# A change to a kernel

A Trainium2 kernel in raw Bass. Each change is traced through the code before it is run; then its result is given, and at the end why.

## The inputs

From the reference program:

~~~python
kernel_name = 'mk_vit_tower_d2_tok_img768_r4_fd49d6'
~~~

The reference program's inputs, by name, type and shape:

~~~text
x: float32 [8, 3, 64, 64]
L0_tok_W0: float32 [64, 48]
L0_tok_b0: float32 [64]
L0_tok_W1: float32 [64, 192]
L0_tok_b1: float32 [64]
L0_tok_W2: float32 [64, 768]
L0_tok_b2: float32 [64]
L0_tok_Wf: float32 [192, 192]
L0_tok_bf: float32 [192]
L0_tok_idx0: int32 [4096]
L0_tok_idx1: int32 [1024]
L0_tok_idx2: int32 [256]
L0_attn_w_in: float32 [576, 192]
L0_attn_w_out: float32 [192, 192]
L0_ffn_router_w: float32 [8, 192]
L0_ffn_w1: float32 [8, 192, 768]
L0_ffn_w2: float32 [8, 768, 192]
L1_attn_W_attn: float32 [192, 576]
L1_attn_b_attn: float32 [576]
L1_attn_P_q: float32 [192, 96]
L1_attn_P_k: float32 [192, 96]
L1_attn_P_v: float32 [192, 96]
L1_attn_W_back: float32 [96, 192]
L1_attn_W_proj: float32 [192, 192]
L1_attn_b_proj: float32 [192]
L1_ffn_Wr: float32 [8, 192]
L1_ffn_W1: float32 [8, 768, 192]
L1_ffn_b1: float32 [8, 768]
L1_ffn_W2: float32 [8, 192, 768]
L1_ffn_b2: float32 [8, 192]
L1_ffn_sW1: float32 [768, 192]
L1_ffn_sb1: float32 [768]
L1_ffn_sW2: float32 [192, 768]
L1_ffn_sb2: float32 [192]
~~~

## The kernel

This version passes the check below. Parts that the changes do not touch are left out, as marked.

~~~python
import concourse.bass as bass
import numpy as np
from concourse import mybir
from contextlib import ExitStack
F32 = mybir.dt.float32
BF16 = mybir.dt.bfloat16
F16 = mybir.dt.float16
I32 = mybir.dt.int32
U32 = mybir.dt.uint32
U8 = mybir.dt.uint8
ALU = mybir.AluOpType
ACT = mybir.ActivationFunctionType
AX = mybir.AxisListType
B, CH, IMG = 8, 3, 64
S, D = 256, 192
T = B * S
P = 128
# ... lines 18 to 20 left out
EMB = 64
H = 12
# ... lines 23 to 25 left out
E, FF = 8, 768
# ... lines 27 to 31 left out
PADDED = 3
AHEAD = 8
class Chain:
    def __init__(self, eng, sem, turn=None, each=0):
        self.eng, self.sem, self.n, self.turn, self.each = eng, sem, 0, turn, each
    def link(self, ins):
        self.n += 1
        ins.then_inc(self.sem, 1)
        self.eng.wait_ge(self.sem, self.n if self.turn is None else self.turn * self.each + self.n)
    def end(self):
        assert self.n == self.each
class Core:
    def __init__(self, nc, ctx):
        self.nc, self.ctx, self.sems, self.kept, self.done = nc, ctx, [], [], []
        self.h = self.sb("h", [P, NT, D], F32)
        self.ident = self.sb("ident", [P, P], F32)
        self.ident16 = self.sb("ident16", [P, P], F16)
        self.identb = self.sb("identb", [P, P], BF16)
        self.stats = self.sb("stats", [P, NT, 6], F32)
        self.scale = self.sb("scale", [P, 6], F32)
# ... lines 52 to 54 left out
    def sb(self, name, shape, dt=F32, ctx=None, side="left"):
        return (ctx or self.ctx).enter_context(self.nc.sbuf_tensor(name, shape, dt, side=side))
    def ps(self, name, shape, dt=F32, ctx=None):
        return (ctx or self.ctx).enter_context(self.nc.psum_tensor(name, shape, dt))
    def sem(self, name):
        self.sems.append(self.nc.alloc_semaphore(name))
        return self.sems[-1]
    def lasting(self, name):
        self.kept.append(self.nc.alloc_semaphore(name))
# ... lines 64 to 71 left out
    def reuse_semaphores(self, last=False):
# ... lines 73 to 77 left out
MATRICES = ("m0_w1", "m0_w2", "m1_w1", "m1_w2", "sh_w1", "sh_w2")
class Weigher:
    def __init__(self, c, a, tag, first, last, ctx, buffers=3, stage=None, places=None, pieces=None, early=0, shared=0):
        self.c, self.a, self.first, self.last = c, a, first, last
# ... lines 82 to 92 left out
        rows, width = src.shape
        return self.places[self.place[n]][0:rows, 0:width], src, self.c.peaks[0:rows, m, e:e + 1]
    def load(self, sp, first=0, last=None):
# ... lines 96 to 104 left out
        src, _, out = self.piece(n)
# ... lines 106 to 108 left out
        src, _, out = self.piece(n)
        self.wait_staged(dve, n)
        self.c.nc.vector.tensor_reduce(out, src, AX.X, ALU.max, apply_absolute_value=True)\
# ... lines 112 to 114 left out
        rows, width = self.a[MATRICES[m]].shape[1:]
# ... lines 116 to 124 left out
        src, _, out = self.in_turn(i, q)
        dve.wait_ge(self.staged[q], i * 16 + 16)
        self.c.nc.vector.tensor_reduce(out, src, AX.X, ALU.max, apply_absolute_value=True)\
# ... lines 128 to 140 left out
        scale, unscale = self.c.scale[:, m], self.c.unscale[:, m]
# ... lines 142 to 148 left out
    COUNT = 2 * E
# ... lines 150 to 163 left out
        self.high, self.low, self.framed, self.differed, self.lowered = (
            c.lasting(f"m0_{n}") for n in ("high", "low", "framed", "differed", "lowered"))
# ... lines 166 to 177 left out
        before = [m for m in range(n) if self.PLACE[m] == self.PLACE[n]]
# ... lines 179 to 189 left out
        src, hi, lo, scale = self.piece(n)
        act.wait_ge(self.staged[self.PLACE[n]], 16 * self.PLACE[0:n + 1].count(self.PLACE[n]))
        act.activation(hi, src, ACT.Identity, scale=scale).then_inc(self.high, 1)
    def difference(self, pe, n, banks):
        src, hi, lo, scale = self.piece(n)
# ... lines 195 to 205 left out
        src, hi, lo, scale = self.piece(n)
# ... lines 207 to 210 left out
        src, hi, lo, scale = self.piece(n)
# ... lines 212 to 221 left out
        self.top = c.sb("a0_top", [P, 8], F32, ctx)
# ... lines 223 to 246 left out
def embed(c, a, scratch, out, proj, xnT, vf, views, scale_of, weigher):
    nc = c.nc
    XS = 4096.0
    EACH = 6
    xn, xs, qk, raw, pad, magic, early, rest = views
    st, sc, top, peak, col, wi = c.stats, proj.sc, proj.top, proj.peak, proj.col, proj.wi
# ... lines 253 to 259 left out
        r0 = rest[:, T + pixels:T + pixels + 2 * B * EMB].rearrange("p (a b f) -> p a b f", a=2, b=B)
        views_of, at = [], 0
        for parts, outer, inner in ((P, 8, B * 12), (P, 2, B * 48), (P, B, 8 * 12), (P, B, 2 * 48), (DC, 2, B * 64),
                                    (DC, B, P)):
# ... lines 264 to 292 left out
        turned, kept, summed, shifted, planted, mixed, zkept, hkept, fused, measured = (
            c.sem(n) for n in ("tok_turned", "tok_kept", "tok_summed", "tok_shifted", "tok_planted", "tok_mixed",
                               "tok_zkept", "tok_hkept", "tok_fused", "tok_measured"))
        folded, wkept, sown, bkept, zset, crossed, widened, raised = (
            c.sem(f"tok_{n}") for n in ("folded", "wkept", "sown", "bkept", "zset", "crossed", "widened", "raised"))
        lower, upper = c.sem("tok_lower"), c.sem("tok_upper")
        chain = c.sem("tok_chain")
# ... lines 300 to 307 left out
        tiles = c.h[:].rearrange("p (b a) d -> p a b d", a=2)
# ... lines 309 to 752 left out
def attention0(c, a, scratch, out, proj, pieces, held):
    nc = c.nc
    RMAX, RABS = bass.bass_isa.ReduceOp.max, bass.bass_isa.ReduceOp.absmax
    sc, top, peak, room, wout, col = proj.sc, proj.top, proj.peak, proj.room, proj.wout, proj.col
    with ExitStack() as s:
# ... lines 758 to 771 left out
        with ExitStack() as s1:
# ... lines 773 to 780 left out
            qk = spare[0:DC, ends[2]:ends[3]].rearrange("p (m t) -> p m t", m=4)
            qki = spare[0:DC, ends[3]:ends[4]].bitcast(BF16).rearrange("p (m t) -> p m t", m=4)
            raw = spare[:, ends[4]:ends[5]].rearrange("p (a g u) -> p a g u", a=2, g=6)
# ... lines 784 to 800 left out
            NR, COUNT, LAST = 6, B * H * 2, 8
# ... lines 802 to 806 left out
            lg, rc, parts, rows, sel = (once[:, places[n]:places[n + 1]] for n in range(5))
            lg = lg.rearrange("p (b h t) -> p b h t", b=B, h=H)
            parts = parts.bitcast(BF16).rearrange("p (b w t) -> p b w t", b=B, t=2)
            rows = rows.bitcast(BF16).rearrange("r (b q) -> r b q", b=B)
            sel = sel.bitcast(BF16).rearrange("r (h q) -> r h q", h=HALFS)
            with ExitStack() as s2:
# ... lines 813 to 815 left out
                fold = c.sb("a0_fold", [P, 2, 8, P], F16, s2)
                pp = c.ps("a0_pp", [P, 2, 4, 2 * S], F32, s2)
                def score(pe, n, k, padded=None):
                    g, img = n % 3, k % B
                    if img < PADDED:
                        if img and padded:
                            pe.wait_ge(padded, 2 * img)
                        for qt in range(2):
                            for j in range(4):
                                r0, t0 = 32 * j, img * S
# ... lines 826 to 839 left out
                scored, read, chain, peaked, reduced, xrounded, lifted, padded, rounded, stored = (
                    c.sem(f"a0m_{n}") for n in ("scored", "read", "chain", "peaked", "reduced", "xrounded", "lifted",
                                                "padded", "rounded", "stored"))
                scored_again = c.sem("a0s_scored")
                with nc.Block(no_gpsimd_drain=True) as block:
# ... lines 845 to 873 left out
                    def _(act):
                        def pad_image(img):
                            t0 = img * S
# ... lines 877 to 884 left out
                        def round_image(img):
                            t0 = img * S
# ... lines 887 to 1043 left out
            with ExitStack() as s2:
# ... lines 1045 to 1049 left out
                copied = c.sem("a0c_copied")
# ... lines 1051 to 1061 left out
                with nc.Block(no_gpsimd_drain=True) as block:
# ... lines 1063 to 1068 left out
                    def _(pe):
                        def shift(i, n):
# ... lines 1071 to 1073 left out
                            for k in range(2):
                                r0 = k * (P // 2)
# ... lines 1076 to 1133 left out
                    def _(dve):
# ... lines 1135 to 1143 left out
                        def fetch(i, par):
                            v.tensor_copy(vnow[:, par], vi[:, bass.ds(i * 4 + 2 * par, 2), :]).then_inc(copied, 1)
# ... lines 1146 to 1176 left out
            with ExitStack() as s2:
# ... lines 1178 to 1192 left out
                pb = c.ps("a0_pb", [P, 2, 1024], BF16, s2)
# ... lines 1194 to 1396 left out
def experts(c, a, scratch, layer, total_d, prepared=None, following=None, back=None, pieces=None):
    nc = c.nc
    L = f"m{layer}"
    HEAD, TAIL, ROW = P, D - P, 2 * D
# ... lines 1401 to 1403 left out
    XS, GATE = 4096.0, float(2 ** 14)
    PRODUCTS = ((0, 0), (0, 1), (1, 0))
    SHARE_HIGH, SHARE_LOW = 3276.0, 0.2 * GATE - 3276.0
    NV, PARTS = 4, 3
    xn_d = scratch["xn"]
    W = 2 * FF
    with ExitStack() as s:
# ... lines 1411 to 1426 left out
        with ExitStack() as s1:
            stage = None if layer else c.sb(f"{L}_stage", [P, W], F32, s1)
            early = c.sb(f"{L}_early", [P, 2, NT * D], F32, s1)
            xn = early[:, 0].rearrange("p (t d) -> p t d", t=NT)
# ... lines 1431 to 1448 left out
            both = c.sb(f"{L}_both", [P, NT + 1, E], BF16, s1)
            ex = c.sb(f"{L}_ex", [P, NT, E], F32, s1)
            den = c.sb(f"{L}_den", [P, NT], F32, s1)
            halves = c.sb(f"{L}_halves", [P, E], F32, s1)
# ... lines 1453 to 1517 left out
            with nc.Block(no_gpsimd_drain=True) as block:
# ... lines 1519 to 1636 left out
                def _(act):
                    act.wait_ge(spread, 1)
                    act.activation(sd[:], rs[:], ACT.Sqrt).then_inc(rooted, 1)
                    def highs(*ns):
# ... lines 1641 to 1711 left out
                def _(dve):
# ... lines 1713 to 1789 left out
                    def mark(z, at, by):
                        shape = [P, NT, COLS]
                        rows = slice(z * NT, (z + 1) * NT)
# ... lines 1793 to 1913 left out
        with ExitStack() as s1:
# ... lines 1915 to 1922 left out
            lowered, downed, stored = ((c.sem(f"{L}f_{n}0"), c.sem(f"{L}f_{n}1"))
# ... lines 1924 to 1935 left out
            with nc.Block(no_gpsimd_drain=True) as block:
# ... lines 1937 to 2111 left out
                def _(dve):
                    v = nc.vector
                    def rows(i, u):
# ... lines 2115 to 2120 left out
                    def hidden(i, u):
                        w = 2 * P if large(i, u) else P
                        for n in range(3):
                            third = slice(n * 2 * w, (n + 1) * 2 * w)
# ... lines 2125 to 2156 left out
class Shared:
    XS = 4096.0
# ... lines 2159 to 2161 left out
    FIRST = ((0, 4), (0, 5), (0, 6), (0, 7), (0, 8), (0, 9), (1, 0), (0, 10), (0, 11), (0, 12), (1, 1), (1, 2),
# ... lines 2163 to 2166 left out
    def __init__(self, c, a, early, pu, xT, b2, ones, ctx):
# ... lines 2168 to 2179 left out
        self.py = c.ps("sh_py", [P, 2, 512], F32, ctx)
        self.loaded = [c.sem(f"sh_loaded{i}") for i in range(4)]
        (self.whigh, self.wlow, self.united, self.split, self.placed, self.upped, self.acted, self.hhigh, self.hlow,
         self.downed, self.added) = (
            c.sem(f"sh_{n}") for n in ("whigh", "wlow", "united", "split", "placed", "upped", "acted", "hhigh", "hlow",
# ... lines 2185 to 2194 left out
    def place_biases(self, sp):
        sp.wait_ge(self.split, 8)
# ... lines 2197 to 2200 left out
    def prepare(self, pool, router):
        c, g = self.c, self.nc.gpsimd
        units = Chain(pool, self.united).link
# ... lines 2204 to 2214 left out
        parts = Chain(pool, self.split).link
        bias, mine, own, scale = self.bb[:, 0:D], self.bb[:, D:D + 1], self.bb[:, D + 1:D + 2], self.bb[:, D + 2:]
# ... lines 2217 to 2224 left out
        src, dst, scale = self.matrices[i]
# ... lines 2226 to 2228 left out
        src, dst, scale = self.matrices[i]
# ... lines 2230 to 2271 left out
    def high(self, act, m):
        n, q = m // FC, m % FC
        act.wait_ge(self.acted, m + 1)
        if n == 1 and q == 0:
            act.wait_ge(self.wlow, 2)
        if n >= 3 and q == 0:
            act.wait_ge(self.downed, 4 * (n - 2))
        act.activation(self.hT[n % 3][:, 0, q, :], self.pu[:, m % 4, :], ACT.Identity, scale=self.hidden_scale)\
           .then_inc(self.hhigh, 1)
    def low(self, dve, m):
        n, q = m // FC, m % FC
        dve.wait_ge(self.hhigh, m + 1)
        self.nc.vector.scalar_tensor_tensor(self.hT[n % 3][:, 1, q, :], self.pu[:, m % 4, :], self.hidden_scale,
                                            self.hT[n % 3][:, 0, q, :], ALU.mult, ALU.subtract).then_inc(self.hlow, 1)
# ... lines 2286 to 2290 left out
class Halves:
    WIDTH = (2 * FF, FC * D)
    COUNT, FRONT, RAW, PARTS = 2 * E, 7, 4, 3
    def __init__(self, c, a, scratch, ctx):
        self.c, self.a, self.scratch = c, a, scratch
        self.raw = c.sb("hv_raw", [P, self.RAW, 2 * FF], F32, ctx)
        self.parts = c.sb("hv_parts", [P, self.PARTS, 2, 2 * FF], F16, ctx)
        self.fetched = [c.sem(f"hv_fetched{i}") for i in range(self.RAW)]
        self.put = [c.sem(f"hv_put{i}") for i in range(self.PARTS)]
        self.highs, self.scaled, self.lowered = (c.sem(f"hv_{n}") for n in ("highs", "scaled", "lowered"))
    def tiles(self, n):
        w = self.WIDTH[n % 2]
        return (self.raw[:, n % self.RAW, 0:w], self.parts[:, n % self.PARTS, :, 0:w],
                self.c.scale[:, 2 + n % 2:3 + n % 2])
    def fetch(self, sp, n):
        if n >= self.COUNT:
            return
        if n >= self.RAW:
            sp.wait_ge(self.lowered, n - self.RAW + 1)
        sp.dma_start(self.tiles(n)[0], self.a["m1_w2" if n % 2 else "m1_w1"][n // 2])\
          .then_inc(self.fetched[n % self.RAW], 16)
    def high(self, act, n):
        raw, parts, scale = self.tiles(n)
        act.wait_ge(self.fetched[n % self.RAW], 16 * (n // self.RAW + 1))
        if n >= self.PARTS:
            self.wait_put(act, n - self.PARTS)
        act.activation(parts[:, 0, :], raw, ACT.Identity, scale=scale).then_inc(self.highs, 1)
    def scale(self, act, n):
        raw, parts, scale = self.tiles(n)
        act.wait_ge(self.highs, n + 1)
        act.activation(raw, raw, ACT.Identity, scale=scale).then_inc(self.scaled, 1)
    def low(self, pool, n):
# ... lines 2323 to 2328 stand in the diff
                     self.tiles(n)[1]).then_inc(self.put[n % self.PARTS], 16)
    def wait_put(self, eng, n):
        eng.wait_ge(self.put[n % self.PARTS], 16 * (n // self.PARTS + 1))
class Folded:
    PARTS = 3
    KS = PARTS * HD1
    def __init__(self, c, a, ctx):
        self.c, self.a = c, a
        self.wa = c.sb("a1_wa", [DC, 2, 3, D + 1], F32, ctx)
        self.pm = c.sb("a1_pm", [DC, 2, 3, DK], F32, ctx)
        self.wb = c.sb("a1_wb", [DC, 2, DK], F32, ctx)
# ... lines 2340 to 2346 stand in the diff
        self.top = c.sb("a1_top", [P, 3], F32, ctx)
        wsc = c.sb("a1_wsc", [P, 4], F32, ctx)
        self.wscale, self.wunscale, self.vscale, self.sscale = (wsc[:, i:i + 1] for i in range(4))
    COUNT = 16 * 7
    def signals(self):
        (self.loaded, self.cleared, self.folded, self.wpeaked, self.wreduced, self.wscaled, self.wfolded, self.whigh,
         self.wlow, self.copied, self.chain) = (
            self.c.sem(f"a1f_{n}") for n in ("loaded", "cleared", "folded", "peaked", "reduced", "scaled", "back",
                                             "high", "low", "copied", "chain"))
    def load(self, sp):
        a = self.a
        for dst, name in ((self.wa, "wa"), (self.pm, "pm"), (self.wb, "wb"), (self.wp, "wp"), (self.rowc, "rowc"),
                          (self.mask, "mask")):
            sp.dma_start(dst[:], a[name]).then_inc(self.loaded, 16)
        sp.dma_start(self.wo[DK:DK + 1, :], a["bproj"]).then_inc(self.loaded, 16)
    def copies(self, part, m):
        rows = DC + m
        src = self.wc1[0:rows, part, m, 0:2 * DK].rearrange("p (h d) -> p h d", h=2 * H)
        return src.unsqueeze(2).to_broadcast([rows, 2 * H, self.PARTS, HD1])
    def triple(self, part, m):
        return self.wch[0:DC + m, part, m, :, :, 0:self.KS].rearrange("p r h (c d) -> p (r h) c d", c=self.PARTS)
    def clear(self, pool):
        pool.memset(self.wch, 0.0).then_inc(self.cleared, 1)
    def fold(self, pe, pq):
        pe.wait_ge(self.loaded, self.COUNT)
        for m in range(2):
# ... lines 2373 to 2378 left out
            last.then_inc(self.folded, 1)
# ... lines 2380 to 2382 left out
        last.then_inc(self.folded, 1)
    def high(self, act, pq):
        act.wait_ge(self.folded, 3)
        act.activation(self.wo[0:DK, :], pq[0:DK, 2, 0:D], ACT.Copy).then_inc(self.wfolded, 1)
        act.wait_ge(self.wscaled, 1)
        for m in range(2):
            act.activation(self.wc1[0:DC + m, 0, m, :], pq[0:DC + m, m, 0:3 * DK], ACT.Identity,
                           scale=self.wscale[0:DC + m]).then_inc(self.whigh, 1)
        act.wait_ge(self.cleared, 1)
        for m in range(2):
            act.wait_ge(self.whigh, m + 1)
            act.activation(self.triple(0, m), self.copies(0, m), ACT.Copy).then_inc(self.copied, 1)
        act.wait_ge(self.wfolded, 1)
        act.wait_ge(self.copied, 4)
# ... lines 2397 to 2400 left out
    def low(self, dve, pq):
        v = self.c.nc.vector
        link = Chain(dve, self.chain).link
        wscale, wunscale = self.wscale, self.wunscale
        link(v.memset(self.top[:], 0.0))
        for m in range(2):
            dve.wait_ge(self.folded, m + 1)
            last = v.tensor_reduce(self.top[0:DC + m, m:m + 1], pq[0:DC + m, m, 0:3 * DK], AX.X, ALU.max,
                                   apply_absolute_value=True)
        link(last)
        v.tensor_reduce(self.top[:, 2:3], self.top[:, 0:2], AX.X, ALU.max).then_inc(self.wpeaked, 1)
        dve.wait_ge(self.wreduced, 1)
        link(v.tensor_scalar(wscale, wscale, 2.0 ** -40, None, ALU.max))
        link(v.tensor_scalar(wunscale.bitcast(I32), wscale.bitcast(I32), 0x7F800000, None, ALU.bitwise_and))
        link(v.tensor_scalar(wunscale, wunscale, 2.0 ** -14, None, ALU.mult))
        v.reciprocal(wscale, wunscale).then_inc(self.wscaled, 1)
        dve.wait_ge(self.wscaled, 1)
        v.tensor_scalar(self.vscale, wunscale, 1.0 / 4096.0, None, ALU.mult)
        v.tensor_scalar(self.sscale, wunscale, wunscale, 2.0 ** 20 / float(HD1) ** 0.5, ALU.mult, ALU.mult)
        link(v.tensor_scalar(self.mask[:], self.mask[:], wscale, wscale, ALU.mult, ALU.mult))
        for m in range(2):
            dve.wait_ge(self.whigh, m + 1)
            v.scalar_tensor_tensor(self.wc1[0:DC + m, 1, m, :], pq[0:DC + m, m, 0:3 * DK], wscale[0:DC + m],
                                   self.wc1[0:DC + m, 0, m, :], ALU.mult, ALU.subtract).then_inc(self.wlow, 1)
        dve.wait_ge(self.cleared, 1)
        for m in range(2):
            dve.wait_ge(self.wlow, m + 1)
            v.tensor_copy(self.triple(1, m), self.copies(1, m)).then_inc(self.copied, 1)
        dve.wait_ge(self.copied, 4)
def attention1(c, a, scratch, weights, back):
    nc = c.nc
    PARTS = 3
    KS = PARTS * HD1
    VW = HD1 + 1
    COLS = 4 * 32
    XS, DOWN, ROW = 4096.0, 2.0 ** -22, float(2 ** 15)
    PRODUCTS = ((0, 0), (0, 1), (1, 0))
    GROUPS = H // 4
    wo, rowc, mask, wch, wc1 = weights.wo, weights.rowc, weights.mask, weights.wch, weights.wc1
    vscale, sscale = weights.vscale, weights.sscale
    with ExitStack() as s:
        vv = c.sb("a1_vv", [P, NT, GROUPS * (COLS + VW)], F32, s)
        cx = c.sb("a1_cx", [P, NT, H, HD1], F32, s)
        halves = Halves(c, a, scratch, s)
# ... lines 2445 to 2450 left out
        with ExitStack() as s1:
            qs = c.sb("a1_qs", [P, GROUPS, T], F16, s1)
            ks = c.sb("a1_ks", [P, GROUPS, T], F16, s1)
            with ExitStack() as s2:
# ... lines 2455 to 2458 left out
                xn = c.sb("a1_xn", [P, NT, D], F32, s2)
# ... lines 2460 to 2473 left out
                with nc.Block(no_gpsimd_drain=True) as block:
# ... lines 2475 to 2552 left out
                    def _(act):
# ... lines 2554 to 2557 left out
                        def x_high(g):
                            act.wait_ge(turned, g + 1)
# ... lines 2560 to 2562 left out
                        def take(i, z0=0, z1=EACH):
                            for z in range(z0, z1):
                                n = i * EACH + z
                                act.wait_ge(multiplied, n + 1)
                                if z < 2 * GROUPS:
                                    r, u = z // GROUPS, scores_before(n)
                                    if u >= 3:
                                        act.wait_ge(kept, u - 2)
# ... lines 2571 to 2604 left out
                    def _(dve):
                        v = nc.vector
                        link = Chain(dve, chain).link
                        def measure(q):
                            quarter = range(4 * q, 4 * q + 4)
# ... lines 2610 to 2618 left out
                        def norm(q):
                            dve.wait_ge(rooted, q + 1)
                            link(v.reciprocal(rs[:, 4 * q:4 * q + 4], sd[:, 4 * q:4 * q + 4]))
                            for t in range(4 * q, 4 * q + 4):
                                v.tensor_scalar(xn[:, t, :], c.h[:, t, :], mv[:, t, 0:1], rs[:, t:t + 1],
                                                ALU.subtract, ALU.mult).then_inc(normed, 1)
# ... lines 2625 to 2630 left out
                        def take(i, z0=0, z1=2 * GROUPS):
                            for z in range(z0, z1):
# ... lines 2633 to 2635 left out
                                v.scalar_tensor_tensor((qs, ks)[r][:, g, i * 512:(i + 1) * 512], pq[:, n % 4, :],
                                                       DOWN, him[:, u % 3, :], ALU.mult, ALU.subtract)\
                                 .then_inc(kept, 1)
# ... lines 2639 to 2659 left out
                        for n in range(2):
                            weigher.weigh(dve, n)
                        take(3)
                        weigher.offer(dve)
# ... lines 2664 to 2672 stand in the diff
                sent = (c.sem("a1r_sent0"), c.sem("a1r_sent1"))
                moved = c.sem("a1r_moved")
                def put_rows(sp, part):
                    t0, t1 = (img * S for img in SPANS[part])
                    sp.dma_start(rows_d[:, t0:t1], rows[:, t0:t1]).then_inc(moved, 16)
                def take_rows(sp, part):
# ... lines 2679 to 2751 stand in the diff
                                        r0, at0 = 32 * hh, img * S
                                        nc.tensor.matmul(pa[:, j, hh, qt * P:(1 + 2 * qt) * P],
# ... lines 2754 to 2798 stand in the diff
                UNITS = H // HG
                e = c.sb("a1_e", [P, 4, HG, 3 * P], F32, s2)
                flat = c.sb("a1_flat", [P, 2, S], F32, s2)
                inv = c.sb("a1_inv", [P, 2, 2, 4, GROUPS], F32, s2)
                pb = c.ps("a1_pb", [P, 2, HG, 512], F32, s2)
                pc = c.ps("a1_pc", [P, 2, 2, S], F32, s2)
                scored, mixed, copied, turned, inverted, taken = (
                    c.sem(f"a1c_{n}") for n in ("scored", "mixed", "copied", "turned", "inverted", "taken"))
                raised = (c.sem("a1c_raised0"), c.sem("a1c_raised1"))
                with nc.Block(no_gpsimd_drain=True) as block:
                    @block.sync
# ... lines 2810 to 2815 stand in the diff
                            j, img = n % 2, n // UNITS
                            at0 = img * S
                            if n % UNITS == 0 and img in (0, LATE):
                                pe.wait_ge(sent[0 if img == 0 else 1], 16 * 4)
                            pe.wait_ge(raised[j], n // 2)
                            for kt in range(2):
                                for hh in range(HG):
# ... lines 2823 to 2838 stand in the diff
                            pe.wait_ge(raised[n % 2], n // 2 + 1)
                            if n % UNITS == 0 and img >= 2:
                                pe.wait_ge(taken, 2 * (img - 1))
                            for kt in range(2):
                                for hh in range(HG):
                                    h = HG * (n % UNITS) + hh
                                    r0 = 32 * (h % 4)
                                    last = nc.tensor.matmul(pc[r0:r0 + 32, img % 2, 0, kt * P:S],
                                                            columns_of(2 * img + kt, h),
                                                            e[:, n % 4, hh, 2 * kt * P:(2 + kt) * P],
                                                            start=(kt == 0 and h < 4), stop=(kt == 1 and h >= H - 4))
                            last.then_inc(mixed, 1)
                        def turn_context(img):
                            pe.wait_ge(copied, img + 1)
# ... lines 2853 to 2855 left out
                            last.then_inc(turned, 1)
                        score(0)
                        score(1)
                        for n in range(UNITS * B):
# ... lines 2860 to 2866 stand in the diff
                    def _(act):
                        scale = act.alloc_register("a1_scale")
                        act.reg_load(scale, sscale[0:1, :].bitcast(I32))
                        for n in range(UNITS * B):
                            act.wait_ge(scored, n + 1)
                            if n >= 4:
                                act.wait_ge(mixed, n - 3)
                            act.activation(e[:, n % 4], pb[:, n % 2, :, 0:3 * P], ACT.Exp, scale=scale)\
                               .then_inc(raised[n % 2], 1)
# ... lines 2876 to 2885 stand in the diff
                            for t in range(2):
                                last = v.reciprocal(inv[:, j, t], rows_of[:, t, :, :, HD1])
                            last.then_inc(inverted, 1)
                            dve.wait_ge(inverted, img + 1)
                            for t in range(2):
                                v.tensor_tensor(cx[:, 2 * img + t].rearrange("p (u j) d -> p j u d", j=4),
                                                rows_of[:, t, :, :, 0:HD1],
                                                inv[:, j, t].unsqueeze(3).to_broadcast([P, 4, GROUPS, HD1]),
                                                ALU.mult).then_inc(taken, 1)
                        dve.wait_ge(taken, 2 * B)
        with ExitStack() as s1:
# ... lines 2897 to 2899 left out
            turned, kept, multiplied, added, oneset, measured = (
                c.sem(f"a1o_{n}") for n in ("turned", "kept", "multiplied", "added", "oneset", "measured"))
            c.retire()
            with nc.Block(no_gpsimd_drain=True) as block:
                @block.tensor
                def _(pe):
                    for g in range(4):
# ... lines 2907 to 2910 left out
                        last.then_inc(turned, 1)
                    pe.wait_ge(oneset, 1)
                    for t in range(NT):
                        pe.wait_ge(kept, t // 4 + 1)
# ... lines 2915 to 2919 left out
                def _(act):
                    for g in range(4):
                        act.wait_ge(turned, g + 1)
                        act.activation(cT[0:DK, g * 512:(g + 1) * 512], pt[0:DK, g, :], ACT.Copy).then_inc(kept, 1)
# ... lines 2924 to 2937 left out
def program(nc, a, out, scratch):
    with ExitStack() as ctx:
        c = Core(nc, ctx)
        split = ExitStack()
# ... lines 2942 to 2954 left out
        c.reuse_semaphores(last=True)
def interpolation(n_in, n_out):
    pos = np.clip((np.arange(n_out, dtype=np.float32) + np.float32(0.5)) * np.float32(n_in / n_out)
                  - np.float32(0.5), 0, n_in - 1).astype(np.float32)
    low = np.floor(pos).astype(np.int32)
    high = np.minimum(low + 1, n_in - 1)
# ... lines 2961 to 2965 left out
def layout(i):
    bfloat16 = np.dtype("bfloat16")
# ... lines 2968 to 3004 left out
    shared = (np.arange(E + 1) == E).astype(np.float32)
# ... lines 3006 to 3010 left out
    cols = 2 * big + small
    firsts = np.concatenate([np.arange(big), big + np.arange(small) // 2])
    seconds = np.concatenate([np.full(big, 99), small - 1 - np.arange(small)])
    f["iota"] = np.broadcast_to(np.stack([firsts, seconds]).astype(np.float32), (P, 2, big + small))
    f["empty"] = (T + np.arange(P)[:, None] + P * (np.arange(cols) % 2)).astype(np.float32)
    f["iota16"] = np.broadcast_to(np.arange(P), (P, P)).astype(np.float16)
    f["numbers"] = np.broadcast_to(np.arange(P)[None, :, None], (P, P, 2 * NT)).astype(np.float16).reshape(P, P * 2 * NT)
    f["names"] = (np.tile(np.arange(NT) * P, 2)[None] + np.arange(P)[:, None] - T // 2).astype(np.float16)
    f["tri"] = np.triu(np.ones((P, P)), 1).astype(bfloat16)
    f["one"] = np.ones((P, P), bfloat16)
    wa = np.concatenate([i["L1_attn_W_attn"], i["L1_attn_b_attn"][None]], 0)
    f["wa"] = wa.T.reshape(3, 2, DC, D + 1).transpose(2, 1, 0, 3)
    pm = np.stack([i["L1_attn_P_q"], i["L1_attn_P_k"], i["L1_attn_P_v"]], 1)
    f["pm"] = pm.reshape(2, DC, 3, DK).transpose(1, 0, 2, 3)
    f["wb"] = i["L1_attn_W_back"].T.reshape(2, DC, DK).transpose(1, 0, 2)
# ... lines 3026 to 3033 stand in the diff
    rowc[:, 1] = (row // HD1 == 1) * 2.0 ** -22
    rowc[:, 3] = (row // HD1 == 3) * -(2.0 ** 15)
# ... lines 3036 to 3042 stand in the diff
    from concourse.bass_utils import run_bass_kernel_spmd as run
    nc = bacc.Bacc("TRN2", target_bir_lowering=False, num_devices=1)
    arrays = {f"in_{k}": v for k, v in layout({k: np.asarray(v) for k, v in inputs.items()}).items()}
    a = {k[3:]: nc.dram_tensor(k, v.shape, mybir.dt.from_np(v.dtype), kind="ExternalInput").ap()
         for k, v in arrays.items()}
    scratch = {k: nc.dram_tensor(f"{k}_d", shape, dt).ap() for k, (shape, dt) in SCRATCH.items()}
# ... lines 3049 to 3052 left out
~~~

## The check

Each version is built for the chip and then run in the instruction-level simulator with its race detector on. The run must end, and the outputs must be finite and agree with the reference within bounds. A version can fail by a data race, a semaphore race, a deadlock, NaN or inf, wrong values, a read of memory that it has not written, or a refusal by the build. The simulator fills memory that was never written with NaN and refuses most reads of bytes that still belong to an earlier tile. The race detector takes semaphore waits and drains, with what follows from them, as order. Queue order serves between TensorE's matmuls and transposes, except in the row-tile case below; on another engine it does not order a compute instruction's write after an earlier compute instruction's read, whatever the distance. It also counts as data races, when nothing orders them, two engines on one PSUM bank and 32-partition quadrant, reads included; two matmuls from different row tiles of one tiling mode into one bank and quadrant; and two Pool instructions in which different Q7 cores both read or both write the same 16 partitions, the cores being counted from each operand's start partition. A wait on an engine's compute instruction covers its earlier compute instructions. Most reads of SBUF or PSUM bytes last written under another tensor's name are refused, padding included.

## Change 1, to the kernel above

~~~diff
--- before.py
+++ after.py
@@ -2323,6 +2323,14 @@
         raw, parts, scale = self.tiles(n)
         pool.wait_ge(self.scaled, n + 1)
         self.c.nc.gpsimd.tensor_tensor(parts[:, 1, :], raw, parts[:, 0, :], ALU.subtract).then_inc(self.lowered, 1)
+    def split(self, dve, n):
+        raw, parts, scale = self.tiles(n)
+        dve.wait_ge(self.fetched[n % self.RAW], 16 * (n // self.RAW + 1))
+        self.wait_put(dve, n - self.PARTS)
+        self.c.nc.vector.tensor_scalar(parts[:, 0, :], raw, scale, None, ALU.mult).then_inc(self.highs, 1)
+        dve.wait_ge(self.highs, n + 1)
+        self.c.nc.vector.scalar_tensor_tensor(parts[:, 1, :], raw, scale, parts[:, 0, :], ALU.mult, ALU.subtract)\
+            .then_inc(self.lowered, 1)
     def store(self, sp, n):
         sp.wait_ge(self.lowered, n + 1)
         sp.dma_start(self.scratch["w2h" if n % 2 else "w1h"][n // 2].rearrange("p (r w) -> p r w", r=2),
@@ -2340,7 +2348,7 @@
         self.wp = c.sb("a1_wp", [DC, 2, D], F32, ctx)
         self.wo = c.sb("a1_wo", [DK + 1, D], F32, ctx)
         self.rowc = c.sb("a1_rowc", [P, 4], F32, ctx)
-        self.mask = c.sb("a1_mask", [P, 5, P], BF16, ctx)
+        self.mask = c.sb("a1_mask", [P, 2, 4, P], BF16, ctx)
         self.room = c.sb("a1_room", [P, 8 * H * 32 + 12 * DK], F16, ctx)
         self.wch = self.room[0:DC + 1, 0:8 * H * 32].rearrange("p (w k r h d) -> p w k r h d", w=2, k=2, r=2, h=H)
         self.wc1 = self.room[0:DC + 1, 8 * H * 32:].rearrange("p (w k d) -> p w k d", w=2, k=2)
@@ -2664,9 +2672,8 @@
                         weigher.scales(dve, link)
                         dve.wait_ge(kept, 8 * GROUPS)
             with ExitStack() as s2:
-                neg = c.sb("a1_neg", [P, B, 2, H], F32, s2)
-                parts = c.sb("a1_parts", [P, B, 2, 4, PARTS, GROUPS], F16, s2)
-                rows = c.sb("a1_rows", [PARTS * H, T], F16, s2)
+                parts = c.sb("a1_parts", [P, B, 2, 4, GROUPS], F16, s2)
+                rows = c.sb("a1_rows", [H, T], F16, s2)
                 rows_d = scratch["rows"]
                 LATE = 5
                 SPANS = ((0, LATE), (LATE, B))
@@ -2679,73 +2686,57 @@
                     t0, t1 = (img * S for img in SPANS[part])
                     sp.wait_ge(moved, 16 * (part + 1))
                     for j in range(4):
-                        n = j * PARTS * GROUPS
-                        sp.dma_start(qs[32 * j + KS:32 * j + KS + PARTS, :, t0:t1],
-                                     rows_d[n:n + PARTS * GROUPS, t0:t1].rearrange("(r g) t -> r g t", r=PARTS))\
+                        sp.dma_start(qs[32 * j + KS:32 * j + KS + 1, :, t0:t1],
+                                     rows_d[j * GROUPS:(j + 1) * GROUPS, t0:t1].unsqueeze(0))\
                           .then_inc(sent[part], 16)
                 def diagonal(bank):
                     return bank.rearrange("p (x c) -> p x c", c=S)[:, :, 0:P]
-                masks = mask[:, 0:1, :].to_broadcast([P, 2, P])
+                def forbid(bank, r0, major, b):
+                    rows32, cols = slice(r0, r0 + 32), slice(32 * b, 32 * (b + 1))
+                    return nc.tensor.matmul(diagonal(bank)[:, :, cols], mask[rows32, major, b, :],
+                                            c.identb[rows32, rows32].unsqueeze(1).to_broadcast([32, 2, 32]),
+                                            start=False, stop=(b == 3))
                 with ExitStack() as s3:
+                    low = c.sb("a1_low", [P, 2, 2, 4, 3 * P], F16, s3)
+                    fold = c.sb("a1_fold", [P, 2, 2, 4, 2, P // 2], F16, s3)
                     pa = c.ps("a1_pa", [P, 2, 4, 512], F32, s3)
-                    scored, chain, split, turned, kept, pchain, warm = (
-                        c.sem(f"a1m_{n}") for n in ("scored", "chain", "split", "turned", "kept", "pchain", "warm"))
-                    read = (c.sem("a1m_read0"), c.sem("a1m_read1"))
-                    LAST = [GROUPS * img1 - 1 for _, img1 in SPANS]
-                    HOMES = (1 - LAST[0] % 2, 0)
+                    scored, copied, folded, found, turned, kept, warm = (
+                        c.sem(f"a1m_{n}") for n in ("scored", "copied", "folded", "found", "turned", "kept", "warm"))
+                    ALL = GROUPS * B
+                    FIRST, AFTER = GROUPS * LATE, GROUPS * LATE + 5
+                    HOMES = (AFTER + 1) % 2, ALL % 2
                     def bank(part):
                         img0, img1 = SPANS[part]
-                        return pa[0:PARTS * H, HOMES[part]].rearrange("r a b -> r (a b)").bitcast(F16)[
-                            :, 0:(img1 - img0) * S]
+                        return pa[0:H, HOMES[part]].rearrange("r a b -> r (a b)").bitcast(F16)[:, 0:(img1 - img0) * S]
                     with nc.Block(no_gpsimd_drain=True) as block:
-                        def split_maxima(eng, g, link, part):
-                            img0, img1 = SPANS[part]
-                            n = LAST[part]
-                            eng.wait_ge(read[n % 2], n // 2 + 1)
-                            eng.wait_ge(read[(n - 1) % 2], (n - 1) // 2 + 1)
-                            top = neg[:, img0:img1].rearrange("p b t (g j) -> p (b t) g j", j=4)
-                            def third(r):
-                                return parts[:, img0:img1, :, :, r, :].rearrange("p b t j g -> p (b t) g j")
-                            link(g.tensor_scalar(neg[:, img0:img1], neg[:, img0:img1], 1.0 / ROW, None, ALU.mult))
-                            for r in range(2):
-                                link(g.tensor_copy(third(r), top))
-                                link(g.tensor_tensor(top, top, third(r), ALU.subtract))
-                            g.tensor_copy(third(2), top).then_inc(split, 1)
                         @block.sync
                         def _(sp):
-                            for n in range(Halves.FRONT - 1, Halves.COUNT):
-                                halves.store(sp, n)
-                                halves.fetch(sp, n + 4)
-                                if n == Halves.COUNT - 4:
-                                    sp.wait_ge(kept, 1)
-                                    put_rows(sp, 0)
-                                if n == Halves.COUNT - 3:
-                                    take_rows(sp, 0)
+                            halves.store(sp, Halves.FRONT - 1)
+                            halves.fetch(sp, Halves.FRONT + 3)
+                            sp.wait_ge(kept, 1)
+                            put_rows(sp, 0)
+                            take_rows(sp, 0)
                         @block.scalar
                         def _(act):
-                            for n in range(Halves.FRONT, Halves.COUNT):
-                                halves.high(act, n)
-                                halves.scale(act, n)
-                                if n == Halves.COUNT - 4:
-                                    t0, t1 = (img * S for img in SPANS[0])
-                                    act.wait_ge(turned, 1)
-                                    act.activation(rows[:, t0:t1], bank(0), ACT.Copy).then_inc(kept, 1)
-                            act.wait_ge(kept, 2)
-                            act.activation(parts[0:1, 0, 0, 0, 0, 0:1], neg[0:1, 0, 0, 0:1], ACT.Exp)\
-                               .then_inc(warm, 1)
+                            for n in range(ALL):
+                                act.wait_ge(scored, n + 1)
+                                if n >= 4:
+                                    act.wait_ge(folded, 3 * (n // 2 - 2) + 2)
+                                act.activation(low[:, n // 2 % 2, n % 2], pa[:, n % 2, :, 0:3 * P], ACT.Copy,
+                                               scale=1.0 / ROW).then_inc(copied, 1)
+                            act.wait_ge(found, 1)
+                            act.activation(low[0:1, 0, 0, 0, 0:1], parts[0:1, 0, 0, 0, 0:1], ACT.Exp).then_inc(warm, 1)
                             act.wait_ge(warm, 1)
                         @block.gpsimd
                         def _(pool):
-                            for n in range(Halves.FRONT - 1, Halves.COUNT):
-                                if n == Halves.COUNT - 5:
-                                    split_maxima(pool, nc.gpsimd, Chain(pool, pchain).link, 0)
-                                halves.low(pool, n)
+                            halves.low(pool, Halves.FRONT - 1)
                         @block.tensor
                         def _(pe):
                             def score(n):
                                 j, img, g = n % 2, n // GROUPS, n % GROUPS
-                                pe.wait_ge(read[j], n // 2)
-                                if n == LAST[0] + 5:
+                                if n >= 2:
+                                    pe.wait_ge(copied, n - 1)
+                                if n == AFTER + 1:
                                     pe.wait_ge(kept, 1)
                                 for qt in range(2):
                                     for hh in range(4):
@@ -2754,45 +2745,65 @@
                                                          qs[r0:r0 + KS, g, at0 + qt * P:at0 + (qt + 1) * P],
                                                          ks[r0:r0 + KS, g, at0:at0 + P * (qt + 1)],
                                                          start=(qt == 0), stop=False)
-                                for hh in range(4):
-                                    last = nc.tensor.matmul(diagonal(pa[:, j, hh]), c.identb[:], masks,
-                                                            start=False, stop=True)
+                                for b in range(4):
+                                    for hh in range(4):
+                                        last = forbid(pa[:, j, hh], 32 * hh, 0, b)
                                 last.then_inc(scored, 1)
-                            def turn_maxima(part):
+                            def turn_maxima(part, units):
                                 img0, img1 = SPANS[part]
-                                pe.wait_ge(split, part + 1)
-                                if part == 0:
-                                    pe.wait_ge(read[HOMES[0]], (LAST[0] + 3) // 2 + 1)
+                                pe.wait_ge(found, GROUPS * img1)
+                                pe.wait_ge(copied, units)
                                 for k, t in enumerate(range(2 * img0, 2 * img1)):
                                     last = nc.tensor.transpose(
                                         bank(part)[:, k * P:(k + 1) * P],
-                                        parts[:, t // 2, t % 2].rearrange("p j r g -> p (j r g)"), c.ident16[:])
+                                        parts[:, t // 2, t % 2].rearrange("p j g -> p (j g)"), c.ident16[:])
                                 last.then_inc(turned, 1)
-                            for n in range(GROUPS * B):
+                            for n in range(ALL):
                                 score(n)
-                                if n == LAST[0] + 4:
-                                    turn_maxima(0)
-                            turn_maxima(1)
+                                if n == AFTER:
+                                    turn_maxima(0, AFTER)
+                            turn_maxima(1, ALL)
                         @block.vector
                         def _(dve):
                             v = nc.vector
-                            link = Chain(dve, chain).link
+                            def narrow(p):
+                                dve.wait_ge(copied, 2 * p + 2)
+                                both = low[:, p % 2]
+                                v.tensor_tensor(both[:, :, :, P:2 * P], both[:, :, :, P:2 * P],
+                                                both[:, :, :, 2 * P:3 * P], ALU.max).then_inc(folded, 1)
+                            def halve(p):
+                                dve.wait_ge(folded, 3 * p + 1)
+                                both = low[:, p % 2, :, :, 0:2 * P].rearrange("p u h (t c) -> p (u h) t c", t=2)
+                                v.tensor_tensor(fold[:, p % 2].rearrange("p u h t c -> p (u h) t c"),
+                                                both[:, :, :, 0:P // 2], both[:, :, :, P // 2:P], ALU.max)\
+                                 .then_inc(folded, 1)
+                            def quarter(p):
+                                dve.wait_ge(folded, 3 * p + 2)
+                                both = fold[:, p % 2].rearrange("p u h t c -> p (u h t) c")
+                                v.tensor_tensor(both[:, :, 0:P // 4], both[:, :, 0:P // 4], both[:, :, P // 4:P // 2],
+                                                ALU.max).then_inc(folded, 1)
                             def maxima(n):
-                                j, img, g = n % 2, n // GROUPS, n % GROUPS
-                                dve.wait_ge(scored, n + 1)
-                                for qt in range(2):
-                                    last = v.tensor_reduce(
-                                        neg[:, img, qt, 4 * g:4 * g + 4], pa[:, j, :, qt * P:(1 + 2 * qt) * P],
-                                        AX.X, ALU.max, negate=True)
-                                last.then_inc(read[j], 1)
+                                p, img, g = n // 2, n // GROUPS, n % GROUPS
+                                dve.wait_ge(folded, 3 * p + 3)
+                                v.tensor_reduce(parts[:, img, :, :, g],
+                                                fold[:, p % 2, n % 2, :, :, 0:P // 4].rearrange("p h t c -> p t h c"),
+                                                AX.X, ALU.max, negate=True).then_inc(found, 1)
                             def keep_maxima(part):
                                 t0, t1 = (img * S for img in SPANS[part])
                                 dve.wait_ge(turned, part + 1)
                                 v.tensor_copy(rows[:, t0:t1], bank(part)).then_inc(kept, 1)
-                            for n in range(GROUPS * B):
-                                maxima(n)
-                            dve.wait_ge(split, 1)
-                            split_maxima(dve, v, link, 1)
+                            for p in range(ALL // 2):
+                                narrow(p)
+                                if p >= 1:
+                                    maxima(2 * p - 2)
+                                halve(p)
+                                if p >= 1:
+                                    maxima(2 * p - 1)
+                                quarter(p)
+                                if p == AFTER // 2:
+                                    keep_maxima(0)
+                            maxima(ALL - 2)
+                            maxima(ALL - 1)
                             keep_maxima(1)
                             dve.wait_ge(kept, 2)
                 HG = 3
@@ -2810,6 +2821,9 @@
                     def _(sp):
                         put_rows(sp, 1)
                         take_rows(sp, 1)
+                        for n in range(Halves.FRONT, Halves.COUNT):
+                            halves.store(sp, n)
+                            halves.fetch(sp, n + 4)
                     @block.tensor
                     def _(pe):
                         def score(n):
@@ -2823,16 +2837,12 @@
                                     h = HG * (n % UNITS) + hh
                                     r0, g = 32 * (h % 4), h // 4
                                     nc.tensor.matmul(pb[:, j, hh, 2 * kt * P:(2 + kt) * P],
-                                                     ks[r0:r0 + KS + PARTS, g, at0 + kt * P:at0 + (kt + 1) * P],
-                                                     qs[r0:r0 + KS + PARTS, g, at0 + kt * P:at0 + S],
+                                                     ks[r0:r0 + KS + 1, g, at0 + kt * P:at0 + (kt + 1) * P],
+                                                     qs[r0:r0 + KS + 1, g, at0 + kt * P:at0 + S],
                                                      start=(kt == 0), stop=False)
                             for b in range(4):
                                 for hh in range(HG):
-                                    r0 = 32 * ((HG * (n % UNITS) + hh) % 4)
-                                    last = nc.tensor.matmul(
-                                        diagonal(pb[:, j, hh])[:, :, 32 * b:32 * (b + 1)], mask[r0:r0 + 32, 1 + b, :],
-                                        c.identb[r0:r0 + 32, r0:r0 + 32].unsqueeze(1).to_broadcast([32, 2, 32]),
-                                        start=False, stop=(b == 3))
+                                    last = forbid(pb[:, j, hh], 32 * ((HG * (n % UNITS) + hh) % 4), 1, b)
                             last.then_inc(scored, 1)
                         def mix(n):
                             img = n // UNITS
@@ -2860,7 +2870,7 @@
                             if n + 2 < UNITS * B:
                                 score(n + 2)
                             mix(n)
-                            if n % UNITS == 0 and n > 0:
+                            if n % UNITS == 2 and n > UNITS:
                                 turn_context(n // UNITS - 1)
                         turn_context(B - 1)
                     @block.scalar
@@ -2876,10 +2886,15 @@
                     @block.vector
                     def _(dve):
                         v = nc.vector
+                        piece = Halves.COUNT - B + 1
+                        for n in range(Halves.FRONT, piece):
+                            halves.split(dve, n)
                         for img in range(B):
                             j = img % 2
                             dve.wait_ge(mixed, UNITS * (img + 1))
                             v.tensor_copy(flat[:, j, :], pc[:, j, 0, :]).then_inc(copied, 1)
+                            if img < B - 1:
+                                halves.split(dve, piece + img)
                             dve.wait_ge(turned, img + 1)
                             rows_of = pc[:, j, 1, :].rearrange("p (t j x) -> p t j x", t=2, j=4)[:, :, :, 0:GROUPS * VW]\
                                 .rearrange("p t j (u d) -> p t j u d", u=GROUPS)
@@ -3026,8 +3041,8 @@
     f["wp"] = i["L1_attn_W_proj"].reshape(2, DC, D).transpose(1, 0, 2)
     f["bproj"] = i["L1_attn_b_proj"][None]
     future = np.triu(np.full((P, P), -1e4 * HD1 ** 0.5 * 2.0 ** -20), 1)
-    by_column = [np.tile(future[32 * b:32 * (b + 1)], (4, 1)) for b in range(4)]
-    f["mask"] = np.stack([future, *by_column], 1).astype(bfloat16)
+    f["mask"] = np.stack([np.stack([np.tile(m[32 * b:32 * (b + 1)], (4, 1)) for b in range(4)], 1)
+                          for m in (future.T, future)], 1).astype(bfloat16)
     row = np.arange(P) % 32
     rowc = np.zeros((P, 4), np.float32)
     rowc[:, 0] = (row // HD1 == 2) * 2.0 ** -22
@@ -3036,7 +3051,7 @@
     f["rowc"] = rowc
     return {k: np.ascontiguousarray(v) for k, v in f.items()}
 OUT_SHAPE = (T + 2 * P, D)
-SCRATCH = {"rows": ((36, T), F16), "qk": ((2 * D, T), BF16), "qk0": ((2 * D, PADDED * S), F32), "xn": ((T + 2 * P, 2 * D), F16), "h": ((T + 2 * P, D), F32),
+SCRATCH = {"rows": ((H, T), F16), "qk": ((2 * D, T), BF16), "qk0": ((2 * D, PADDED * S), F32), "xn": ((T + 2 * P, 2 * D), F16), "h": ((T + 2 * P, D), F32),
            "w1h": ((E, P, 4 * FF), F16), "w2h": ((E, P, 2 * FC * D), F16)}
 def kernel(**inputs):
     import concourse.bacc as bacc
~~~

### Trace

1. The hunks, in order.
- `Halves.split` is new. It runs on the Vector engine, reads `raw`, writes both planes of `parts`, waits on `fetched`, `put` and `highs`, and increments `highs` and `lowered`.
- `mask` goes from [P,5,P] to [P,2,4,P] BF16.
- `neg` goes. `parts` becomes [P,8,2,4,3] F16 and `rows` becomes [12,T] F16.
- `take_rows` now moves one row per j. `forbid` is added.
- `low` and `fold` are new SBUF tensors. New semaphores are `copied`, `folded` and `found`; `read`, `split`, `chain` and `pchain` go. `AFTER` and `HOMES` are new.
- Sync, Scalar and Pool keep only piece 6 of the halves. Scalar copies `pa` to `low`.
- PE masks by row tile and has new waits. Vector runs `narrow`, `halve`, `quarter`, `maxima` and `keep_maxima`.
- The second block stores pieces 7 to 15 and fetches pieces 11 to 15, uses `KS + 1` rows, moves `turn_context`, and splits on Vector.
- `layout` and `SCRATCH` follow the new shapes.

2. Constants: B=8, H=12, GROUPS=3, so ALL=24. LATE=5 gives FIRST=15 and AFTER=20. HOMES = (21%2, 24%2) = (1, 0). UNITS is 4. Halves.COUNT is 16 and FRONT is 7.

3. `split`, n=7: it waits `fetched[3]` at 32 and `wait_put(dve, 4)`, so `parts` slot 1 is free. `highs` then reaches 8, and `dve.wait_ge(self.highs, n + 1)` orders the read of plane 0. Can `raw` be refetched too early? Fetch 11 waits `lowered` at 8, which this split raises. All inputs are in SBUF starting at partition 0. Nothing is wrong here.

4. Mask data: the inner stack gives [P,4,P], the outer one [P,2,4,P], matching the tile. In `forbid` with major 0, out[q, 32b+r] = future.T[32b+r, q] = future[q, 32b+r], non-zero for key above query, as wanted. Major 1 uses `future` with rows as queries, for an output laid out [key, query]. Values are consistent. The product matmuls of head hh read partitions from 32*hh, and `forbid(pa[:, j, hh], 32 * hh, 0, b)` uses the same row tile, so these matmuls bring no bank of `pa` two row tiles.

5. `take_rows`: destination [1,3,t], source `rows_d[3j:3j+3]` unsqueezed to [1,3,t]. The transpose flattens `p j g`, so row 3j+g is head j of group g. That agrees. The multiplier row KS of `ks` is not touched by the diff.

6. `low` slots. Scalar copy n writes `low[:, n//2%2, n%2]`. For n=4 it waits `folded` ≥ 3*(2-2)+2 = 2, the count after `halve(0)`, which is the last read of slot 0. Vector raises `folded` to 3p+1, 3p+2 and 3p+3 in its own order, so the numbers mean what the waits take them to mean. Middle n=12: it waits 3*4+2=14, which is halve(4). Good.

7. `fold` slots. `halve(2)` writes slot 0, which maxima(0) and maxima(1) read in iteration p=1. It waits `folded` at 7, the count of narrow(2), issued after both. A wait on an engine's compute instruction covers its earlier compute instructions, so the write after read has an order. `maxima(2p-2)` waits 3p, quarter(p-1). Ordered as well.

8. PE and PSUM. score(2) waits `copied` ≥ 1, so half 0 of `pa` has been drained by Scalar. Vector does not read `pa` except in `keep_maxima`, so Scalar and Vector might meet on a bank only there. After score(20), `turn_maxima(0, 20)` waits `found` ≥ 15 and `copied` ≥ 20, then transposes into half 1, last used by score 19. Half 1 is next overwritten by score(21). That is why `if n == AFTER + 1: pe.wait_ge(kept, 1)` stands there.

9. Who raises `kept`, and when? Only `keep_maxima`, since Scalar's former increment was removed. Part 0 is called by `if p == AFTER // 2: keep_maxima(0)`, at the end of iteration p=10. That iteration begins with `narrow(10)`, which has `dve.wait_ge(copied, 2 * p + 2)`, so 22. Question: can `copied` reach 22 before `kept` is 1?
- `copied` rises by one per Scalar copy. Value 22 is the copy n=21, which has `act.wait_ge(scored, n + 1)`, so scored ≥ 22.
- `scored` = 22 comes from the last matmul of score(21).
- score(21) first waits `copied` ≥ 20, which is met, then `kept` ≥ 1.
- `kept` ≥ 1 comes only after narrow(10) in Vector's stream.

10. Recheck for an off-by-one. Scores 0 to 20 give scored=21, and Scalar takes copies 0 to 20, so copied=21. Copy 20 needs folded ≥ 3*8+2=26. Iteration 9 waits copied 20 and completes, taking folded to 30, so Scalar is not held. found after iteration 9 is 18, so `turn_maxima(0)` runs and turned=1. Vector is then in iteration 10 at `copied` ≥ 22 with 21 present. PE is at `kept` ≥ 1 with 0. Scalar is at scored ≥ 22 with 21. Sync waits `kept` ≥ 1. Pool does only piece 6 and touches none of these semaphores. The cycle is PE → Vector → Scalar → PE, on every schedule. No branch skips it: AFTER//2 is 10, and narrow(10) covers units 20 and 21.

11. Remaining places, briefly. Scalar's warm-up writes `low[0:1, 0, 0, 0, 0:1]` after copy 23, whose wait is folded ≥ 29. halve(10), which reads that element, is folded 32. Only `kept` could add order: score(21) waits for it, and keep_maxima(0) comes after quarter(10) as written. That path is the one that cannot complete, so this access is never reached.

12. Second block: pieces 7 and 8 are split first, then 9 to 15 for img 0 to 6, which makes nine pieces for nine stores. `turn_context(0)` comes at n=6, before mix(8) waits `taken` ≥ 2, so no cycle arises there.

13. Build rules: `low` takes 2*2*4*384*2 = 12288 bytes and `fold` 4096 per partition. `neg` gives back 768. The full SBUF total depends on left-out lines and cannot be formed. The reduction into F16 is a max rather than a sum. The operands of `tensor_tensor` merge cleanly: u has stride 4*384 and h stride 384.

14. Weighing: slots, masks and rows hold up on the printed lines. The one certain fault is the circular wait around unit 21, where `keep_maxima(0)` is placed one pair too late for the PE wait that needs it. No earlier race was found that would be reported first. The forecast is a hang in the maxima block, with a small remainder for an unseen refusal by the build.

Verdict before the run: it deadlocks (chance of passing: 3 in 100).

### Result

The version deadlocked.

~~~text
DeadlockException: Deadlock detected!
simulate(): machine quiescent with 52 timeline(s) still parked — deadlock:
  core 0 I-8181: parked on SemWait { wait: SyncWait { sync_type: semaphore, id: 145, ant_name: Some("a1m_kept"), wait_mode: sem_ge_imm, wait_value: Some(1), wait_reg: None }, receive_overhead_ns: 0 }
  core 0 I-8249: parked on SemWait { wait: SyncWait { sync_type: semaphore, id: 140, ant_name: Some("a1m_scored"), wait_mode: sem_ge_imm, wait_value: Some(22), wait_reg: None }, receive_overhead_ns: 4 }
  core 0 I-8803: parked on SemWait { wait: SyncWait { sync_type: semaphore, id: 145, ant_name: Some("a1m_kept"), wait_mode: sem_ge_imm, wait_value: Some(1), wait_reg: None }, receive_overhead_ns: 29 }
~~~

## Trying a fix

Step 9 found it: I-8181 is Sync before `put_rows(sp, 0)`, I-8249 Scalar copy 21 at `a1m_scored` 22, I-8803 score(21) at `a1m_kept` 1. `keep_maxima(0)` must precede narrow(10). Moving it exposes step 11's warm-up write, which must then wait for halve(10).

~~~diff
--- before.py
+++ after.py
@@ -2725,5 +2725,5 @@
                                 act.activation(low[:, n // 2 % 2, n % 2], pa[:, n % 2, :, 0:3 * P], ACT.Copy,
                                                scale=1.0 / ROW).then_inc(copied, 1)
-                            act.wait_ge(found, 1)
+                            act.wait_ge(found, ALL)
                             act.activation(low[0:1, 0, 0, 0, 0:1], parts[0:1, 0, 0, 0, 0:1], ACT.Exp).then_inc(warm, 1)
                             act.wait_ge(warm, 1)
@@ -2801,5 +2801,5 @@
                                     maxima(2 * p - 1)
                                 quarter(p)
-                                if p == AFTER // 2:
+                                if p == AFTER // 2 - 1:
                                     keep_maxima(0)
                             maxima(ALL - 2)
~~~

After iteration 9, `found` is 18 and `copied` can reach 20, so `turn_maxima(0, AFTER)` runs and `kept` rises before Vector needs copy 21. The later `found` wait, 24, puts the warm-up write behind every read of `low`, and Vector reaches it without any help from the warm-up. No space is added. What remains is the second block, hidden so far by the hang, and the F16 range of the masked scores. Chance of passing: 85 in 100.

The patched version passed the check.

The run confirms that the two edits together pass; neither was run alone, so it does not show that the race detector would have reported the warm-up write. The patched version was not run on a chip. The patch cures the ring and keeps the whole change. `found` at `ALL` is more than the warm-up needs, since halve(10) is `folded` 32; it also holds the warm-up behind the last maxima, which do not touch `low`. A wait for that count, or a separate target for the warm-up, would be narrower.

## Why change 1 failed

The deciding rule comes from the code: no wait may depend, directly or through other engines, on an increment that its own stream issues behind it. A chip would hang too, since no engine in the ring can move first; the Trainium skill, "Debugging Trainium Hangs", lists an unsatisfiable set of semaphore waits as a usual cause of a hang.

Before the change, Scalar raised the first `kept`, and its stream waited for no later unit of the maxima block.

The second edit rests on the check's rule for a write after another engine's read: semaphore waits or drains, or what follows from them, must order it. The former warm-up had `act.wait_ge(kept, 2)` and wrote `parts`.

The trace in hindsight. The forecast was right. Steps 9 and 10 decided it, and their counts 22, 21, 26, 30 and 18 recount correctly.

Step 1 is false at "Sync, Scalar and Pool keep only piece 6 of the halves": Scalar keeps no halves call, only Sync and Pool do. It is also wrong that `HOMES` is new: the kernel already had `HOMES = (1 - LAST[0] % 2, 0)`, and the change redefines it.

Step 11 named the second access, which the hang kept out of reach. With `keep_maxima(0)` one trip earlier and the warm-up left as it was, nothing would order it; that combination was not run. The patched version orders it by `act.wait_ge(found, ALL)`.

The ring settled nothing about the masks or the `KS` row of `ks`, the latter resting on left-out lines. The patched version leaves both as the change made them, and it passed.

To carry over. When units are regrouped, as from single units to pairs, or a hand-over moves, recompute each hand-over placed between trips: the stream that raises a semaphore must not first wait for a unit that the semaphore's waiter issues only after its wait for that semaphore.
